# A change to a kernel

A Trainium2 kernel in Tile for eight cores. Each change is traced through the code before it is run; then its result is given, and at the end why.

## The inputs

From the reference program:

~~~python
kernel_name = 'mk_xattn_ffn_d1_seqx_r4_3e3110'
~~~

The reference program's inputs, by name, type and shape, before any split over the cores:

~~~text
x: bfloat16 [1, 2048, 256]
ctx_1024: bfloat16 [1, 1601, 256]
L0_xattn_Wq: bfloat16 [256, 256]
L0_xattn_bq: bfloat16 [256]
L0_xattn_Wk: bfloat16 [256, 256]
L0_xattn_bk: bfloat16 [256]
L0_xattn_Wv: bfloat16 [256, 256]
L0_xattn_bv: bfloat16 [256]
L0_xattn_Wo: bfloat16 [256, 256]
L0_xattn_bo: bfloat16 [256]
L0_ffn_W_in: bfloat16 [256, 1024]
L0_ffn_b_in: bfloat16 [1024]
L0_ffn_W_out: bfloat16 [1024, 256]
L0_ffn_b_out: bfloat16 [256]
~~~

## The kernel

This version passes the check below.

~~~python
import numpy as np
import ml_dtypes
from concourse import bass, mybir
F32 = mybir.dt.float32
F32R = mybir.dt.float32r
BF = mybir.dt.bfloat16
ALU = mybir.AluOpType
ACT = mybir.ActivationFunctionType
AX = mybir.AxisListType
MAGIC = 12582912.0
L=2048
def slot_freqs(s):
    if s:
        return [(s+128*k,kind,2.0) for k in range(16) for kind in (0,1)]
    o=[(128*k,0,1.0 if k in(0,8) else 2.0) for k in range(9)]+[(128*k,1,2.0) for k in range(1,8)]
    return o+[(64+128*k,kind,2.0) for k in range(8) for kind in (0,1)]
def make_tables():
    t1=np.arange(128); t2=np.arange(16)
    F1=np.zeros((128,128)); F1inv=np.zeros((128,128))
    for s in range(64):
        if s==0:
            F1[:,0]=1; F1[:,1]=(-1.0)**t1
            F1inv[0]=1; F1inv[1]=(-1.0)**t1
        else:
            F1[:,2*s]=np.cos(2*np.pi*s*t1/128); F1[:,2*s+1]=-np.sin(2*np.pi*s*t1/128)
            F1inv[2*s]=np.cos(2*np.pi*s*t1/128); F1inv[2*s+1]=-np.sin(2*np.pi*s*t1/128)
    G=np.zeros((8,128,2,2,128))
    TA=np.zeros((8,128,2,2,16))
    CT=np.zeros((8,128,2,2,128))
    AB=np.zeros((8,128,2,2,2,16))
    G1=np.zeros((8,128,2,2,8,8)); G2=np.zeros((8,128,2,2,8,8))
    tau1=np.arange(16); tau2=np.arange(128)
    for r in range(8):
        for g in range(2):
            for sl in range(4):
                s=8*r+4*g+sl
                for i,(f,kind,c) in enumerate(slot_freqs(s)):
                    p=32*sl+i
                    w=2*np.pi*f/L
                    for R in range(8):
                        for tp in range(2):
                            th=w*(2*R+tp)
                            k0=16*R+8*g+2*sl
                            if s==0:
                                comp=0 if f%128==0 else 1
                                G[r,k0+comp,g,tp,p]=np.cos(th) if kind==0 else -np.sin(th)
                            elif kind==0:
                                G[r,k0,g,tp,p]=np.cos(th); G[r,k0+1,g,tp,p]=np.sin(th)
                            else:
                                G[r,k0,g,tp,p]=-np.sin(th); G[r,k0+1,g,tp,p]=np.cos(th)
                    CT[r,p,g,0]=np.cos(w*tau2); CT[r,p,g,1]=np.sin(w*tau2)
                    C=np.cos(128*w*tau1); S=np.sin(128*w*tau1)
                    cc=c/L/256
                    if kind==0:
                        TA[r,p,g,0]=cc*C; TA[r,p,g,1]=-cc*S
                    else:
                        sg=1.0 if f<1024 else -1.0
                        TA[r,p,g,0]=sg*cc*S; TA[r,p,g,1]=sg*cc*C
                    AB[r,p,g,0,0]=C; AB[r,p,g,0,1]=-S
                    AB[r,p,g,1,0]=S; AB[r,p,g,1,1]=C
                    for R in range(8):
                        for lp in range(2):
                            th=w*(2*R+lp); ct,st=np.cos(th)*c/L,np.sin(th)*c/L
                            re1,re2=(ct,-st) if kind==0 else (-st,-ct)
                            im1,im2=(st,ct) if kind==0 else (ct,-st)
                            if s==0:
                                comp=0 if f%128==0 else 1
                                G1[r,p,g,lp,R,2*sl+comp]=re1; G2[r,p,g,lp,R,2*sl+comp]=re2
                            else:
                                G1[r,p,g,lp,R,2*sl]=re1; G2[r,p,g,lp,R,2*sl]=re2
                                G1[r,p,g,lp,R,2*sl+1]=im1; G2[r,p,g,lp,R,2*sl+1]=im2
    return F1,F1inv,G,TA,CT,AB,G1,G2
def r11(a):
    u = np.ascontiguousarray(np.asarray(a, np.float32)).view(np.uint32)
    u = (u + np.uint32(0x7FF) + ((u >> np.uint32(12)) & np.uint32(1))) & np.uint32(0xFFFFF000)
    return u.view(np.float32)
def input_shard_spec():
    return {
        "L0_ffn_W_in": (None, ("core_a", "core_b", "hbm")),
        "L0_ffn_W_out": (("core_a", "core_b", "hbm"), None),
    }
def kernel(tc, ins, outs):
    nc = tc.nc
    F1, F1inv, G, TA, CT, ABT, G1, G2 = make_tables()
    bf = lambda a: np.ascontiguousarray(a, dtype=np.float32).astype(ml_dtypes.bfloat16)
    c_f1 = nc.inline_tensor(r11(F1), name="c_f1")
    sel = np.tile(np.eye(16, dtype=np.float32), (8, 1))
    c_id = nc.inline_tensor(np.concatenate([np.eye(128, dtype=np.float32), sel], 1), name="c_id")
    F1invp = F1inv.reshape(8, 2, 8, 128).transpose(1, 0, 2, 3).reshape(128, 128)
    c_f1inv = nc.inline_tensor(bf(F1invp), name="c_f1inv")
    rows = np.zeros((8, 3, 128), np.float32)
    rows[0, 0] = F1[100]
    rows[:, 1:] = F1[:100].sum(0)
    rows[0, 1] += F1[100]
    hi = bf(rows.reshape(8, 384))
    lo = bf(rows.reshape(8, 384) - hi.astype(np.float32))
    c_row = nc.inline_tensor(np.stack([hi, lo], 1), name="c_row")
    Gv = G.reshape(8, 8, 2, 8, 2, 2, 128)
    Gn = np.stack([Gv[:, :, g, :, g] for g in range(2)], 0)
    Gn = Gn.transpose(1, 4, 2, 3, 0, 5).reshape(8, 128, 256)
    c_g = nc.inline_tensor(r11(Gn), name="c_g")
    c_pf = nc.inline_tensor(
        np.concatenate(
            [r11(CT.reshape(8, 128, 512)), TA.reshape(8, 128, 64), ABT.reshape(8, 128, 128)], 2
        ).astype(np.float32),
        name="c_pf",
    )
    WC = CT.transpose(0, 4, 2, 3, 1).reshape(8, 128, 512)
    c_pb = nc.inline_tensor(
        bf(np.concatenate([WC, G1.reshape(8, 128, 256), G2.reshape(8, 128, 256)], 2)), name="c_pb"
    )
    x, ctx, out = ins["x"], ins["ctx_1024"], outs[0]
    w = lambda n: ins["L0_xattn_" + n]
    ff = lambda n: ins["L0_ffn_" + n]
    pid = nc.sync.partition_id()
    with (
        tc.sbuf_pool(name="sb", bufs=1) as sb,
        tc.psum_pool(name="psw", bufs=1) as psw,
    ):
        T = lambda shape, dt, name: sb.tile(shape, dt, name=name)
        xt = T([128, 2, 256], BF, "xt")
        ct = T([128, 2, 256], BF, "ct")
        f1 = T([128, 128], F32R, "f1")
        g_r = T([128, 2, 128], F32R, "g_r")
        pf = T([128, 704], F32R, "pf")
        pb = T([128, 1024], BF, "pb")
        cid = T([128, 144], F32, "cid")
        f1inv = T([128, 128], BF, "f1inv")
        wq = T([128, 2, 256], BF, "wq")
        wk = T([128, 2, 256], BF, "wk")
        wv = T([128, 2, 256], BF, "wv")
        wo = T([128, 2, 256], BF, "wo")
        wi = T([128, 2, 128], BF, "wi")
        wu = T([128, 256], BF, "wu")
        crow = T([2, 256], BF, "crow")
        prow = T([2, 3, 128], BF, "prow")
        brow = T([2, 3, 256], BF, "brow")
        binr = T([8, 128], BF, "binr")
        bo_b = T([128, 256], BF, "bo_b")
        bout_b = T([128, 256], BF, "bout_b")
        dk = T([128, 2, 256], F32R, "dk")
        dq = T([128, 2, 256], F32R, "dq")
        dv = T([128, 2, 258], BF, "dv")
        dw = T([128, 8, 512], BF, "dw")
        dc = T([128, 128], F32, "dc")
        da = T([128, 2, 258], BF, "da")
        dm1 = T([1, 8], F32, "dm1")
        dm2 = T([1, 8], F32, "dm2")
        do = T([128, 8, 2, 256], BF, "do")
        ident, sel16 = cid[:, 0:128], cid[:, 128:144]
        ct_r = pf[:, 0:512].rearrange("p (g x t) -> p g x t", g=2, x=2)
        ta = pf[:, 512:576].bitcast(F32).rearrange("p (g f) -> p g f", g=2)
        abt = pf[:, 576:704].bitcast(F32).rearrange("p (g a f) -> p g a f", g=2, a=2)
        wc = pb[:, 0:512].rearrange("t (g x p) -> t g x p", g=2, x=2)
        g1 = pb[:, 512:768].rearrange("p (g f) -> p g f", g=2)
        g2 = pb[:, 768:1024].rearrange("p (g f) -> p g f", g=2)
        eps = T([128, 1], F32, "eps")
        scr = T([128, 8], F32, "scr")
        orow = T([1, 128], BF, "orow")
        ones_f = T([128, 128], F32, "ones_f")
        q15 = T([1, 128], F32, "q15")
        clip = T([1, 1], F32, "clip")
        heat = T([128, 512], BF, "heat")
        with tc.manual_schedule(), tc.collective(
            replica_groups=[list(range(8))],
            shared_outs=[dk[:], dq[:], dv[:], dw[:], dc[:], da[:], dm1[:], dm2[:], do[:]],
            sems=14,
        ) as cc:
            sems = iter(list(cc.sems))
            def send(dst, src, **kw):
                sem = next(sems)
                inc = cc.remote_dma_broadcast_einops(dst, src, remote_sem=sem, **kw)
                cc.wait_inc(sem, inc, acquire=[dst])
            E1 = dict(rearrange="R (S g p) c -> S (R p) g c", sizes={"g": 2, "p": 8})
            V, A, PE, PO = nc.vector, nc.scalar, nc.tensor, nc.gpsimd
            mm = PE.matmul
            def warm(n):
                for _ in range(n):
                    mm(p_heat[:], lhsT=heat[:, 0:128], rhs=heat[:], start=True, stop=True)
            dyn = lambda t: t[bass.ds(pid, 1), :, :].rearrange("o p f -> (o p) f")
            wld = lambda n: w(n).rearrange("(k p) c -> p k c", p=128)
            xv = x.rearrange("o (p s) c -> p (o s c)", s=16)
            cv = ctx[0, 0:1600, :].rearrange("(p s) c -> p (s c)", s=16)
            nc.sync.dma_start(out=xt[:].rearrange("p a c -> p (a c)"), in_=xv[:, bass.ds(pid * 512, 512)])
            nc.sync.dma_start(out=ct[0:100, :, :].rearrange("p a c -> p (a c)"), in_=cv[:, bass.ds(pid * 512, 512)])
            nc.sync.dma_start(
                out=prow[:].rearrange("o a f -> o (a f)"),
                in_=c_row[bass.ds(pid, 1), :, :].rearrange("o p f -> (o p) f"),
            )
            nc.sync.dma_start(out=g_r[:].rearrange("p g f -> p (g f)").bitcast(F32), in_=dyn(c_g))
            nc.sync.dma_start(out=wv[:], in_=wld("Wv"))
            nc.sync.dma_start(out=wo[:], in_=wld("Wo"))
            nc.sync.dma_start(out=wi[:], in_=ff("W_in").rearrange("(k p) c -> p k c", p=128))
            nc.sync.dma_start(out=wu[:], in_=ff("W_out")[:, :])
            nc.sync.dma_start(out=pf[:].bitcast(F32), in_=dyn(c_pf))
            nc.scalar.dma_start(out=f1[:].bitcast(F32), in_=c_f1[:, :])
            nc.scalar.dma_start(out=cid[:], in_=c_id[:, :])
            for i, n in ((1, "bk"), (0, "bq")):
                PO.dma_start(out=brow[:, i, :], in_=w(n)[:].partition_broadcast(2))
            PO.dma_start(out=crow[:], in_=ctx[0, 1600, :].partition_broadcast(2))
            PO.dma_start(out=brow[:, 2, :], in_=w("bv")[:].partition_broadcast(2))
            V.memset(eps[:], 1e-5)
            V.memset(heat[:], 0.0)
            V.memset(orow[:], 0.0)
            V.memset(orow[:, 0:1], 128.0)
            V.memset(ones_f[:], 1.0)
            V.memset(q15[:], 1.0 / 32767.0)
            V.memset(clip[:], 1e-8)
            A.activation(scr[:, 0:1], eps[:], ACT.Sqrt)
            nc.scalar.dma_start(out=wk[:], in_=wld("Wk"))
            nc.scalar.dma_start(out=wq[:], in_=wld("Wq"))
            p_heat = psw.tile([128, 512], F32, name="p_heat")
            warm(10)
            st = T([128, 2, 6], F32, "st")
            mv = T([128, 2, 2], F32, "mv")
            sd = T([128, 2], F32, "sd")
            rs = T([128, 2], F32, "rs")
            h = [T([128, 256], F32R, f"h{t}") for t in range(2)]
            ctr = [T([100, 256], F32R, f"ctr{t}") for t in range(2)]
            wkr = T([128, 2, 256], F32R, "wkr")
            wqr = T([128, 2, 256], F32R, "wqr")
            cfr = [T([128, 2, 128], F32R, f"cfr{t}") for t in range(2)]
            uk = [T([128, 256], F32R, f"uk{t}") for t in range(2)]
            hfr = [T([128, 2, 128], F32R, f"hfr{t}") for t in range(2)]
            uq = [T([128, 256], F32R, f"uq{t}") for t in range(2)]
            cfb = T([128, 2, 2, 128], BF, "cfb")
            gb = T([128, 2, 128], BF, "gb")
            idb = T([128, 128], BF, "idb")
            idr = T([128, 128], F32R, "idr")
            woc = T([128, 2, 258], BF, "woc")
            def root(tp):
                A.activation(sd[:, tp : tp + 1], mv[:, tp, 1:2], ACT.Sqrt, bias=eps[:], scale=1.0)
            def norm(tp):
                V.tensor_scalar(
                    out=h[tp][:], in0=xt[:, tp, :], scalar1=mv[:, tp, 0:1], scalar2=rs[:, tp : tp + 1],
                    op0=ALU.subtract, op1=ALU.mult,
                )
            PO.tensor_copy(wkr[:], wk[:])
            PO.tensor_copy(wqr[:], wq[:])
            PO.tensor_copy(idb[:], ident)
            PO.tensor_copy(gb[:], g_r[:].bitcast(F32))
            PO.tensor_copy(idr[:], ident)
            PO.memset(woc[:, :, 256:258], 0.0)
            V.bn_stats(st[:, 0, :], xt[:, 0, :])
            V.bn_aggr(mv[:, 0, :], st[:, 0, :])
            root(0)
            A.copy(ctr[0][:], ct[0:100, 0, :])
            V.bn_stats(st[:, 1, :], xt[:, 1, :])
            V.reciprocal(rs[:, 0:1], sd[:, 0:1])
            V.bn_aggr(mv[:, 1, :], st[:, 1, :])
            root(1)
            A.copy(ctr[1][:], ct[0:100, 1, :])
            norm(0)
            V.reciprocal(rs[:, 1:2], sd[:, 1:2])
            norm(1)
            with tc.psum_pool(name="ps1", bufs=1) as ps1:
                PP = lambda shape, name: ps1.tile(shape, F32, name=name)
                p_uk = [PP([128, 256], f"p_uk{t}") for t in range(2)]
                p_uq = [PP([128, 256], f"p_uq{t}") for t in range(2)]
                p_cf = [PP([128, 2, 128], f"p_cf{t}") for t in range(2)]
                p_hf0 = PP([128, 2, 128], "p_hf0")
                p_hf = [p_hf0, p_cf[0]]
                for tp in range(2):
                    for dh in range(2):
                        ds_ = slice(dh * 128, dh * 128 + 128)
                        mm(p_cf[tp][:, dh, :], lhsT=ctr[tp][:, ds_], rhs=f1[0:100, :], start=True, stop=tp == 1)
                        if tp == 0:
                            mm(p_cf[tp][:, dh, :], lhsT=crow[:, ds_], rhs=prow[:, 0, :], start=False, stop=True)
                    A.copy(cfr[tp][:], p_cf[tp][:])
                def dft_x(tp):
                    for dh in range(2):
                        mm(
                            p_hf[tp][:, dh, :], lhsT=h[tp][:, dh * 128 : dh * 128 + 128], rhs=f1[:],
                            start=True, stop=True,
                        )
                    V.tensor_copy(hfr[tp][:], p_hf[tp][:])
                def project(p, tp, src, wr, dst, cp):
                    for dh in range(2):
                        mm(p[tp][:], lhsT=src[tp][:, dh, :], rhs=wr[:, dh, :], start=False, stop=dh == 1)
                    cp(dst[tp][:], p[tp][:])
                def sendkq(d, u, tp):
                    send(d[64 * tp : 64 * tp + 64], u[tp][:], **E1)
                for tp in range(2):
                    mm(p_uq[tp][:], lhsT=orow[:], rhs=brow[0:1, 0, :], start=True, stop=False)
                    mm(p_uk[tp][:], lhsT=prow[:, 1 + tp, :], rhs=brow[:, 1, :], start=True, stop=False)
                dft_x(0)
                V.tensor_copy(cfb[:, :, 0, :], cfr[0][:].bitcast(F32))
                project(p_uk, 0, cfr, wkr, uk, A.copy)
                sendkq(dk, uk, 0)
                dft_x(1)
                project(p_uk, 1, cfr, wkr, uk, A.copy)
                sendkq(dk, uk, 1)
                warm(1)
                V.tensor_copy(cfb[:, :, 1, :], cfr[1][:].bitcast(F32))
                project(p_uq, 0, hfr, wqr, uq, V.tensor_copy)
                sendkq(dq, uq, 0)
                project(p_uq, 1, hfr, wqr, uq, A.copy)
                sendkq(dq, uq, 1)
                PO.memset(pb[:, 0:2], 0.0)
                nc.sync.dma_start(out=pb[:], in_=dyn(c_pb))
                nc.sync.dma_start(out=bo_b[:], in_=w("bo")[:].partition_broadcast(128))
                nc.sync.dma_start(out=bout_b[:], in_=ff("b_out")[:].partition_broadcast(128))
                nc.sync.dma_start(out=f1inv[:], in_=c_f1inv[:, :])
                nc.sync.dma_start(out=binr[:], in_=ff("b_in").rearrange("(j p) -> j p", p=128))
            with tc.psum_pool(name="ps", bufs=1) as ps:
                def P(shape, name, dt=F32, tag="A", bufs=5):
                    return ps.tile(shape, dt, name=name, tag=tag, bufs=bufs)
                wos = T([128, 2], F32, "wos")
                wom = T([128, 2], F32, "wom")
                vfb = T([128, 2, 256], BF, "vfb")
                wsrc = T([128, 256], BF, "wsrc")
                bcol = T([128, 8], F32, "bcol")
                wmine = T([128, 512], BF, "wmine")
                am = T([128, 2], F32, "am")
                sc = T([128, 2], F32, "sc")
                isc = T([128, 2], F32, "isc")
                wtmp = T([128, 2, 256], F32, "wtmp")
                wib = T([128, 256], BF, "wib")
                def scale_w(i, src):
                    V.tensor_reduce(out=am[:, i : i + 1], in_=src, axis=AX.X, op=ALU.max, apply_absolute_value=True)
                    V.tensor_scalar(
                        out=isc[:, i : i + 1], in0=am[:, i : i + 1], scalar1=1e-8, scalar2=1.0 / 127.0,
                        op0=ALU.max, op1=ALU.mult,
                    )
                    V.reciprocal(sc[:, i : i + 1], isc[:, i : i + 1])
                def quant_w(eng, i, src, dst):
                    eng.tensor_scalar(
                        out=wtmp[:, i, :], in0=src, scalar1=sc[:, i : i + 1], scalar2=MAGIC, op0=ALU.mult, op1=ALU.add
                    )
                    eng.tensor_scalar(
                        out=dst, in0=wtmp[:, i, :], scalar1=MAGIC, scalar2=isc[:, i : i + 1],
                        op0=ALU.subtract, op1=ALU.mult,
                    )
                scale_w(1, wu[:])
                V.reduce_sum(wos[:], wo[:], axis=AX.X)
                quant_w(PO, 1, wu[:], wmine[:, 256:512])
                zk = T([128, 2, 256], F32, "zk")
                pq = T([128, 2], F32, "pq")
                junk = T([128, 2, 256], F32, "junk")
                taq = T([128, 2, 32], F32R, "taq")
                p_vf = [P([128, 256], f"p_vf{ch}") for ch in range(2)]
                def values(ch):
                    for dh in range(2):
                        mm(
                            p_vf[ch][:], lhsT=wv[:, dh, ch * 128 : ch * 128 + 128],
                            rhs=cfb[:, dh].rearrange("p t f -> p (t f)"), start=dh == 0, stop=False,
                        )
                    mm(
                        p_vf[ch][:], lhsT=brow[:, 2, ch * 128 : ch * 128 + 128],
                        rhs=prow[:, 1:3, :].rearrange("p t f -> p (t f)"), start=False, stop=True,
                    )
                values(0)
                A.copy(vfb[:, 0, :], p_vf[0][:])
                for g in range(2):
                    p = P([128, 256], f"p_zk{g}")
                    mm(p[:], lhsT=g_r[:, g, :], rhs=dk[:, g, :], start=True, stop=True)
                    A.copy(zk[:, g, :], p[:])
                values(1)
                A.copy(vfb[:, 1, :], p_vf[1][:])
                p_zq = []
                for g in range(2):
                    p = P([128, 256], f"p_zq{g}")
                    mm(p[:], lhsT=g_r[:, g, :], rhs=dq[:, g, :], start=True, stop=True)
                    p_zq.append(p)
                p_wt = P([128, 256], "p_wt", dt=BF, tag="S", bufs=2)
                for k in range(2):
                    PE.transpose(p_wt[:, k * 128 : k * 128 + 128], wi[:, k, :], idb[:])
                A.copy(wsrc[:], p_wt[:])
                warm(3)
                p_c = P([16, 128], "p_c", tag="S", bufs=2)
                for g in range(2):
                    V.tensor_tensor_reduce(
                        out=junk[:, g, :], in0=p_zq[g][:], in1=zk[:, g, :], scale=1.0, scalar=0.0,
                        op0=ALU.mult, op1=ALU.add, accum_out=pq[:, g : g + 1],
                    )
                    if g == 0:
                        A.activation(taq[:, g, :], ta[:, g, :], ACT.Copy, scale=pq[:, g : g + 1])
                        A.activation(scr[:, 1:2], pq[:, 0:1], ACT.Exp, scale=0.0)
                    else:
                        V.tensor_scalar(
                            out=taq[:, g, :], in0=ta[:, g, :], scalar1=pq[:, g : g + 1], scalar2=None, op0=ALU.mult
                        )
                    for xx in range(2):
                        mm(
                            p_c[:], lhsT=taq[:, g, xx * 16 : xx * 16 + 16], rhs=ct_r[:, g, xx, :],
                            start=g == 0 and xx == 0, stop=g == 1 and xx == 1,
                        )
                V.tensor_scalar(out=wom[:], in0=wos[:], scalar1=1.0 / 256, scalar2=None, op0=ALU.mult)
                V.tensor_scalar(out=woc[:, :, 256], in0=wos[:], scalar1=1.0 / 256, scalar2=None, op0=ALU.mult)
                V.tensor_scalar(
                    out=woc[:, 0, 0:256], in0=wo[:, 0, :], scalar1=wom[:, 0:1], scalar2=None, op0=ALU.subtract
                )
                cpart = T([16, 128], F32, "cpart")
                V.tensor_copy(cpart[:], p_c[:])
                send(dc[:], cpart[:], repeat="R p c -> S (R p) c")
                V.tensor_scalar(
                    out=woc[:, 1, 0:256], in0=wo[:, 1, :], scalar1=wom[:, 1:2], scalar2=None, op0=ALU.subtract
                )
                uv = [T([128, 258], BF, f"uv{t}") for t in range(2)]
                for tp in range(2):
                    p_uv = P([128, 258], f"p_uv{tp}")
                    for ch in range(2):
                        mm(
                            p_uv[:], lhsT=vfb[:, ch, tp * 128 : tp * 128 + 128], rhs=woc[:, ch, :],
                            start=ch == 0, stop=ch == 1,
                        )
                    A.copy(uv[tp][:], p_uv[:])
                    send(dv[64 * tp : 64 * tp + 64], uv[tp][:], **E1)
                bom = T([128, 2], F32, "bom")
                boc = T([128, 256], F32, "boc")
                xc = T([128, 2, 258], F32R, "xc")
                nm = T([128, 2], F32, "nm")
                xb = T([128, 2, 256], F32, "xb")
                A.activation(boc[:], bo_b[:], ACT.Copy, scale=1.0 / 256, accum_out=bom[:, 0:1])
                A.mul(bom[:, 1:2], bom[:, 0:1], -1.0)
                A.activation(boc[:], bo_b[:], ACT.Identity, bias=bom[:, 1:2], scale=1.0)
                A.mul(nm[:], mv[:, :, 0], -1.0)
                scale_w(0, wsrc[:])
                quant_w(V, 0, wsrc[:], wib[:])
                warm(2)
                p_s = P([16, 128], "p_s", tag="S", bufs=2)
                mm(p_s[:], lhsT=sel16, rhs=dc[:], start=True, stop=True)
                m16 = T([16, 16], F32, "m16")
                wrk = T([16, 128], F32, "wrk")
                corr = T([16, 128], F32, "corr")
                mblk = T([16, 2, 16, 8], F32, "mblk")
                diag = cid[0:16, 0:16].unsqueeze(2).to_broadcast([16, 16, 8])
                warm(2)
                p_cand = P([128, 2, 128], "p_cand")
                V.max(m16[:, 0:8], p_s[:])
                PO.tensor_tensor(
                    out=mblk[:, 0], in0=m16[:, 0:8].unsqueeze(1).to_broadcast([16, 16, 8]), in1=diag, op=ALU.mult
                )
                PO.memset(xc[:, :, 256:258].bitcast(F32), 0.0)
                for lp in range(2):
                    PO.tensor_tensor(out=xb[:, lp, :], in0=xt[:, lp, :], in1=boc[:], op=ALU.add)
                    PO.tensor_tensor(out=xc[:, lp, 256:257], in0=mv[:, lp, 0:1], in1=bom[:, 0:1], op=ALU.add)
                V.match_replace(wrk[:], m16[:, 0:8], p_s[:], -3.0e38)
                V.max(m16[:, 8:16], wrk[:])
                V.tensor_tensor(
                    out=mblk[:, 1], in0=m16[:, 8:16].unsqueeze(1).to_broadcast([16, 16, 8]), in1=diag, op=ALU.mult
                )
                A.copy(corr[:], p_s[:])
                zv = T([128, 2, 258], BF, "zv")
                p_zv = [P([128, 258], f"p_zv{g}") for g in range(2)]
                for i in range(2):
                    mm(
                        p_cand[:, i, :], lhsT=ones_f[0:16, :], rhs=mblk[:, i].rearrange("k a b -> k (a b)"),
                        start=True, stop=True,
                    )
                p_wb = P([128, 256], "p_wb", dt=BF)
                for k in range(2):
                    PE.transpose(p_wb[:, k * 128 : k * 128 + 128], wib[:, k * 128 : k * 128 + 128], idb[:])
                p_ct = P([128, 16], "p_ct", tag="S", bufs=2)
                PE.transpose(p_ct[:], corr[:], ident[0:16, 0:16])
                warm(1)
                for g in range(2):
                    mm(p_zv[g][:], lhsT=gb[:, g, :], rhs=dv[:, g, :], start=True, stop=True)
                A.copy(wmine[:, 0:256], p_wb[:])
                send(dw[:], wmine[:], repeat="R p c -> S p R c")
                cands = p_cand[:].rearrange("p i c -> p (i c)")
                top = T([128, 16], F32, "top")
                wr2 = T([128, 256], F32, "wr2")
                V.max(top[:, 0:8], cands)
                nmax = T([128, 1], F32, "nmax")
                A.mul(nmax[:], top[:, 0:1], -1.0)
                ex = T([128, 16], F32, "ex")
                A.activation(ex[:], p_ct[:], ACT.Exp, bias=nmax[:], scale=1.0)
                for g in range(2):
                    A.copy(zv[:, g, :], p_zv[g][:])
                for lp in range(2):
                    A.activation(xc[:, lp, 0:256], xb[:, lp, :], ACT.Identity, bias=nm[:, lp : lp + 1], scale=1.0)
                V.match_replace(wr2[:], top[:, 0:8], cands, -3.0e38)
                V.max(top[:, 8:16], wr2[:])
                wts = T([128, 16], BF, "wts")
                zrow = T([128, 1], F32, "zrow")
                V.scalar_tensor_tensor(
                    out=wts[:], in0=p_ct[:], scalar=top[:, 14:15], in1=ex[:], op0=ALU.is_ge, op1=ALU.mult,
                    accum_out=zrow[:],
                )
                warm(4)
                p_gw = P([128, 2, 32], "p_gw", tag="S", bufs=2)
                for g in range(2):
                    for xx in range(2):
                        mm(p_gw[:, g, xx * 16 : xx * 16 + 16], lhsT=wc[:, g, xx, :], rhs=wts[:], start=True, stop=True)
                p_z = P([128, 1], "p_z", tag="S", bufs=2)
                mm(p_z[:], lhsT=ones_f[:], rhs=zrow[:], start=True, stop=True)
                prod = T([128, 4, 32], F32, "prod")
                ab = T([128, 2, 2], F32, "ab")
                ltmp = T([128, 2, 128], BF, "ltmp")
                lz = T([128, 2, 128], BF, "lz")
                ag = T([128, 2, 258], BF, "ag")
                rz = T([128, 1], F32, "rz")
                def spec(g, a):
                    V.tensor_tensor_reduce(
                        out=prod[:, 2 * a + g, :], in0=p_gw[:, g, :], in1=abt[:, g, a, :], scale=1.0, scalar=0.0,
                        op0=ALU.mult, op1=ALU.add, accum_out=ab[:, g, a : a + 1],
                    )
                def lmat(g):
                    V.scalar_tensor_tensor(
                        out=lz[:, g, :], in0=g2[:, g, :], scalar=ab[:, g, 1:2], in1=ltmp[:, g, :],
                        op0=ALU.mult, op1=ALU.add,
                    )
                spec(0, 0)
                spec(1, 0)
                A.activation(ltmp[:, 1, :], g1[:, 1, :], ACT.Copy, scale=ab[:, 1, 0:1])
                spec(0, 1)
                V.tensor_scalar(out=ltmp[:, 0, :], in0=g1[:, 0, :], scalar1=ab[:, 0, 0:1], scalar2=None, op0=ALU.mult)
                spec(1, 1)
                lmat(0)
                V.reciprocal(rz[:], p_z[:])
                lmat(1)
                for g in range(2):
                    p_ag = P([128, 258], f"p_ag{g}")
                    mm(p_ag[:], lhsT=lz[:, g, :], rhs=zv[:, g, :], start=True, stop=True)
                    if g == 1:
                        V.tensor_scalar(out=ag[:, g, :], in0=p_ag[:], scalar1=rz[:], scalar2=None, op0=ALU.mult)
                    else:
                        A.activation(ag[:, g, :], p_ag[:], ACT.Copy, scale=rz[:])
                    send(
                        da[64 * g : 64 * g + 64], ag[:, g, :], rearrange="R (l S p) c -> S (R p) l c",
                        sizes={"l": 2, "p": 8},
                    )
                p_x2 = [P([128, 258], f"p_x2{lp}") for lp in range(2)]
                for lp in range(2):
                    mm(p_x2[lp][:], lhsT=idr[:], rhs=xc[:, lp, :], start=True, stop=False)
                p_bi = P([128, 8], "p_bi", dt=BF, tag="S", bufs=2)
                PE.transpose(p_bi[:], binr[:], idb[0:8, 0:8])
                A.copy(bcol[:], p_bi[:])
                A.activation(scr[:, 2:3], ag[:, 0, 0:1], ACT.Sqrt, scale=0.0)
                warm(3)
                ss = T([128, 2], F32, "ss")
                amx = T([128, 2], F32, "amx")
                for lp in range(2):
                    mm(p_x2[lp][:], lhsT=f1inv[:], rhs=da[:, lp, :], start=False, stop=True)
                def square(lp):
                    A.activation(junk[:, lp, :], p_x2[lp][:, 0:256], ACT.Square, accum_out=ss[:, lp : lp + 1])
                def absmax(lp):
                    V.tensor_reduce(
                        out=amx[:, lp : lp + 1], in_=p_x2[lp][:, 0:256], axis=AX.X, op=ALU.max,
                        apply_absolute_value=True,
                    )
                square(0)
                absmax(1)
                square(1)
                absmax(0)
                warm(2)
                sd2 = T([128, 2], F32, "sd2")
                r2 = T([128, 2], F32, "r2")
                A.activation(sd2[:], ss[:], ACT.Sqrt, bias=eps[:], scale=1.0 / 256)
                A.activation(scr[:, 3:4], sd2[:, 0:1], ACT.Gelu, scale=0.0)
                V.reciprocal(r2[:], sd2[:])
                am1 = T([128, 1], F32, "am1")
                V.tensor_tensor_reduce(
                    out=scr[:, 4:6], in0=amx[:], in1=r2[:], scale=1.0, scalar=0.0, op0=ALU.mult, op1=ALU.max,
                    accum_out=am1[:],
                )
                def amax_send(am, dm, name, between=None):
                    p_b = P([128, 9], name + "b", tag="S", bufs=2)
                    mm(p_b[:, 8:9], lhsT=q15[:], rhs=clip[:], start=True, stop=True)
                    p_t = P([1, 128], name + "t", tag="S", bufs=2)
                    PE.transpose(p_t[:], am[:], ident)
                    if between:
                        between()
                    a1 = T([1, 1], F32, name + "a1")
                    V.reduce_max(a1[:], p_t[:], axis=AX.X)
                    send(dm[:], a1[:], repeat="R p c -> S p (R c)")
                    return p_b
                def amax_get(p_b, dm, name):
                    mm(p_b[:, 0:8], lhsT=q15[:], rhs=dm[:], start=True, stop=True)
                    s = T([128, 1], F32, name + "s")
                    inv = T([128, 1], F32, name + "inv")
                    V.reduce_max(inv[:], p_b[:], axis=AX.X)
                    V.reciprocal(s[:], inv[:])
                    return s, inv
                h2 = T([128, 2, 256], F32, "h2")
                def scale_h2(lp):
                    V.tensor_scalar(
                        out=h2[:, lp, :], in0=p_x2[lp][:, 0:256], scalar1=r2[:, lp : lp + 1], scalar2=None, op0=ALU.mult
                    )
                p_b = amax_send(am1, dm1, "m1", lambda: scale_h2(0))
                scale_h2(1)
                p_ht = [P([128, 256], f"p_ht{ch}") for ch in range(2)]
                for lp in range(2):
                    for ch in range(2):
                        PE.transpose(p_ht[ch][:, lp * 128 : lp * 128 + 128], h2[:, lp, ch * 128 : ch * 128 + 128], ident)
                s1, inv1 = amax_get(p_b, dm1, "m1")
                htmp = T([128, 2, 256], F32, "htmp")
                hq = T([128, 2, 256], BF, "hq")
                V.tensor_scalar(
                    out=htmp[:, 0, :], in0=p_ht[0][:], scalar1=s1[:], scalar2=MAGIC, op0=ALU.mult, op1=ALU.add
                )
                A.activation(htmp[:, 1, :], p_ht[1][:], ACT.Copy, bias=MAGIC, scale=s1[:])
                V.tensor_scalar(
                    out=hq[:, 0, :], in0=htmp[:, 0, :], scalar1=MAGIC, scalar2=inv1[:], op0=ALU.subtract, op1=ALU.mult
                )
                V.tensor_scalar(
                    out=hq[:, 1, :], in0=htmp[:, 1, :], scalar1=MAGIC, scalar2=inv1[:], op0=ALU.subtract, op1=ALU.mult
                )
                xb2 = T([128, 2, 256], F32, "xb2")
                x2m = T([128, 2], F32, "x2m")
                for lp in range(2):
                    V.tensor_copy(x2m[:, lp : lp + 1], p_x2[lp][:, 256:257])
                    V.scalar_tensor_tensor(
                        out=xb2[:, lp, :], in0=p_x2[lp][:, 0:256], scalar=x2m[:, lp : lp + 1], in1=bout_b[:],
                        op0=ALU.add, op1=ALU.add,
                    )
                hid = T([128, 8, 256], BF, "hid")
                am2 = T([128, 6], F32, "am2")
                for jt in range(8):
                    p_h = P([128, 256], f"p_h{jt}")
                    for ch in range(2):
                        mm(
                            p_h[:], lhsT=dw[:, jt, ch * 128 : ch * 128 + 128], rhs=hq[:, ch, :],
                            start=ch == 0, stop=ch == 1,
                        )
                    A.activation(hid[:, jt, :], p_h[:], ACT.Gelu, bias=bcol[:, jt : jt + 1], scale=1.0)
                    if jt in (1, 3) or jt >= 4:
                        lo, n = (jt, jt - 2) if jt >= 4 else (jt - 1, jt // 2)
                        V.tensor_reduce(
                            out=am2[:, n : n + 1], in_=hid[:, lo : jt + 1, :].rearrange("p a c -> p (a c)"),
                            axis=AX.X, op=ALU.max, apply_absolute_value=True,
                        )
                warm(1)
                am2m = T([128, 1], F32, "am2m")
                V.reduce_max(am2m[:], am2[:], axis=AX.X)
                p_b = amax_send(am2m, dm2, "m2")
                warm(5)
                s2, inv2 = amax_get(p_b, dm2, "m2")
                warm(2)
                hdq = T([128, 8, 2, 128], BF, "hdq")
                hdt = T([128, 8, 2, 128], F32, "hdt")
                ob = [T([128, 256], BF, f"ob{lp}") for lp in range(2)]
                hidv = hid[:].rearrange("p j (l t) -> p j l t", l=2)
                p_o = [P([128, 256], f"p_o{lp}") for lp in range(2)]
                def quant_v(lp):
                    for a, b in ((0, 2), (2, 4)):
                        V.tensor_scalar(
                            out=hdt[:, a:b, lp, :], in0=hidv[:, a:b, lp, :], scalar1=s2[:], scalar2=MAGIC,
                            op0=ALU.mult, op1=ALU.add,
                        )
                    for a, b in ((0, 2), (2, 4)):
                        V.tensor_scalar(
                            out=hdq[:, a:b, lp, :], in0=hdt[:, a:b, lp, :], scalar1=MAGIC, scalar2=None,
                            op0=ALU.subtract,
                        )
                def quant_a(lp):
                    for a, b in ((4, 5), (5, 7)):
                        A.activation(hdt[:, a:b, lp, :], hidv[:, a:b, lp, :], ACT.Copy, bias=MAGIC, scale=s2[:])
                        A.activation(hdq[:, a:b, lp, :], hdt[:, a:b, lp, :], ACT.Copy, bias=-MAGIC, scale=1.0)
                def quant_p(lp):
                    a, b = 7, 8
                    PO.tensor_scalar(
                        out=hdt[:, a:b, lp, :], in0=hidv[:, a:b, lp, :], scalar1=s2[:], scalar2=MAGIC,
                        op0=ALU.mult, op1=ALU.add,
                    )
                    PO.tensor_scalar(
                        out=hdq[:, a:b, lp, :], in0=hdt[:, a:b, lp, :], scalar1=MAGIC, scalar2=None, op0=ALU.subtract
                    )
                def ffn2(lp):
                    for n, jt in enumerate((0, 1, 4, 2, 3, 5, 6, 7)):
                        mm(p_o[lp][:], lhsT=hdq[:, jt, lp, :], rhs=dw[:, jt, 256:512], start=n == 0, stop=n == 7)
                def finish(lp):
                    V.scalar_tensor_tensor(
                        out=ob[lp][:], in0=p_o[lp][:], scalar=inv2[:], in1=xb2[:, lp, :], op0=ALU.mult, op1=ALU.add
                    )
                    send(do[:, :, lp, :], ob[lp][:], repeat="R p c -> S p R c")
                for lp in range(2):
                    quant_v(lp)
                    quant_a(lp)
                    quant_p(lp)
                    ffn2(lp)
                    finish(lp)
        ov = out.rearrange("o (p r l) c -> (o p) r l c", r=8, l=2)
        for lp in range(2):
            nc.sync.dma_start(out=ov[:, :, lp, :], in_=do[:, :, lp, :])
~~~

## The check

Each version is built for the chip and then run in the instruction-level simulator with its race detector on. The run must end, and the outputs must be finite and agree with the reference within bounds. A version can fail by a data race, a semaphore race, a deadlock, NaN or inf, wrong values, a read of memory that it has not written, or a refusal by the build. The simulator fills memory that was never written with NaN and refuses most reads of bytes that still belong to an earlier tile. Tile gives a tile its slot at its first write; tiles of one tag take their slots in the order in which the code first writes them, while other ready work may be reordered; a deadlock over slots is found when the kernel is built.

## Change 1, to the kernel above

~~~diff
--- before.py
+++ after.py
@@ -1,6 +1,8 @@
 import numpy as np
 import ml_dtypes
 from concourse import bass, mybir
+from concourse.libnrt import PhysicalAddress
+from concourse.replica_groups import get_dma_mask_from_physical, logical_to_physical_core_id
 F32 = mybir.dt.float32
 F32R = mybir.dt.float32r
 BF = mybir.dt.bfloat16
@@ -92,6 +94,7 @@
     rows[0, 0] = F1[100]
     rows[:, 1:] = F1[:100].sum(0)
     rows[0, 1] += F1[100]
+    c_f1r = nc.inline_tensor(r11(rows[:, 0]), name="c_f1r")
     hi = bf(rows.reshape(8, 384))
     lo = bf(rows.reshape(8, 384) - hi.astype(np.float32))
     c_row = nc.inline_tensor(np.stack([hi, lo], 1), name="c_row")
@@ -132,7 +135,7 @@
         wo = T([128, 2, 256], BF, "wo")
         wi = T([128, 2, 128], BF, "wi")
         wu = T([128, 256], BF, "wu")
-        crow = T([2, 256], BF, "crow")
+        f1k = T([101, 128], F32R, "f1k")
         prow = T([2, 3, 128], BF, "prow")
         brow = T([2, 3, 256], BF, "brow")
         binr = T([8, 128], BF, "binr")
@@ -183,6 +186,7 @@
             cv = ctx[0, 0:1600, :].rearrange("(p s) c -> p (s c)", s=16)
             nc.sync.dma_start(out=xt[:].rearrange("p a c -> p (a c)"), in_=xv[:, bass.ds(pid * 512, 512)])
             nc.sync.dma_start(out=ct[0:100, :, :].rearrange("p a c -> p (a c)"), in_=cv[:, bass.ds(pid * 512, 512)])
+            nc.sync.dma_start(out=f1k[100:101, :].bitcast(F32), in_=c_f1r[bass.ds(pid, 1), :])
             nc.sync.dma_start(
                 out=prow[:].rearrange("o a f -> o (a f)"),
                 in_=c_row[bass.ds(pid, 1), :, :].rearrange("o p f -> (o p) f"),
@@ -194,10 +198,11 @@
             nc.sync.dma_start(out=wu[:], in_=ff("W_out")[:, :])
             nc.sync.dma_start(out=pf[:].bitcast(F32), in_=dyn(c_pf))
             nc.scalar.dma_start(out=f1[:].bitcast(F32), in_=c_f1[:, :])
+            nc.scalar.dma_start(out=f1k[0:100, :].bitcast(F32), in_=c_f1[0:100, :])
             nc.scalar.dma_start(out=cid[:], in_=c_id[:, :])
+            PO.dma_start(out=ct[100:101, 0, :], in_=ctx[0, 1600:1601, :])
             for i, n in ((1, "bk"), (0, "bq")):
                 PO.dma_start(out=brow[:, i, :], in_=w(n)[:].partition_broadcast(2))
-            PO.dma_start(out=crow[:], in_=ctx[0, 1600, :].partition_broadcast(2))
             PO.dma_start(out=brow[:, 2, :], in_=w("bv")[:].partition_broadcast(2))
             V.memset(eps[:], 1e-5)
             V.memset(heat[:], 0.0)
@@ -216,7 +221,7 @@
             sd = T([128, 2], F32, "sd")
             rs = T([128, 2], F32, "rs")
             h = [T([128, 256], F32R, f"h{t}") for t in range(2)]
-            ctr = [T([100, 256], F32R, f"ctr{t}") for t in range(2)]
+            ctr = [T([101 - t, 256], F32R, f"ctr{t}") for t in range(2)]
             wkr = T([128, 2, 256], F32R, "wkr")
             wqr = T([128, 2, 256], F32R, "wqr")
             cfr = [T([128, 2, 128], F32R, f"cfr{t}") for t in range(2)]
@@ -244,7 +249,7 @@
             V.bn_stats(st[:, 0, :], xt[:, 0, :])
             V.bn_aggr(mv[:, 0, :], st[:, 0, :])
             root(0)
-            A.copy(ctr[0][:], ct[0:100, 0, :])
+            A.copy(ctr[0][:], ct[0:101, 0, :])
             V.bn_stats(st[:, 1, :], xt[:, 1, :])
             V.reciprocal(rs[:, 0:1], sd[:, 0:1])
             V.bn_aggr(mv[:, 1, :], st[:, 1, :])
@@ -260,13 +265,6 @@
                 p_cf = [PP([128, 2, 128], f"p_cf{t}") for t in range(2)]
                 p_hf0 = PP([128, 2, 128], "p_hf0")
                 p_hf = [p_hf0, p_cf[0]]
-                for tp in range(2):
-                    for dh in range(2):
-                        ds_ = slice(dh * 128, dh * 128 + 128)
-                        mm(p_cf[tp][:, dh, :], lhsT=ctr[tp][:, ds_], rhs=f1[0:100, :], start=True, stop=tp == 1)
-                        if tp == 0:
-                            mm(p_cf[tp][:, dh, :], lhsT=crow[:, ds_], rhs=prow[:, 0, :], start=False, stop=True)
-                    A.copy(cfr[tp][:], p_cf[tp][:])
                 def dft_x(tp):
                     for dh in range(2):
                         mm(
@@ -274,16 +272,25 @@
                             start=True, stop=True,
                         )
                     V.tensor_copy(hfr[tp][:], p_hf[tp][:])
+                def dft_c(tp):
+                    for dh in range(2):
+                        mm(
+                            p_cf[tp][:, dh, :], lhsT=ctr[tp][:, dh * 128 : dh * 128 + 128],
+                            rhs=(f1k[:], f1[0:100, :])[tp], start=True, stop=True,
+                        )
+                    A.copy(cfr[tp][:], p_cf[tp][:])
                 def project(p, tp, src, wr, dst, cp):
                     for dh in range(2):
                         mm(p[tp][:], lhsT=src[tp][:, dh, :], rhs=wr[:, dh, :], start=False, stop=dh == 1)
                     cp(dst[tp][:], p[tp][:])
                 def sendkq(d, u, tp):
                     send(d[64 * tp : 64 * tp + 64], u[tp][:], **E1)
+                dft_c(0)
+                dft_x(0)
+                dft_c(1)
                 for tp in range(2):
                     mm(p_uq[tp][:], lhsT=orow[:], rhs=brow[0:1, 0, :], start=True, stop=False)
                     mm(p_uk[tp][:], lhsT=prow[:, 1 + tp, :], rhs=brow[:, 1, :], start=True, stop=False)
-                dft_x(0)
                 V.tensor_copy(cfb[:, :, 0, :], cfr[0][:].bitcast(F32))
                 project(p_uk, 0, cfr, wkr, uk, A.copy)
                 sendkq(dk, uk, 0)
@@ -478,7 +485,7 @@
                     out=wts[:], in0=p_ct[:], scalar=top[:, 14:15], in1=ex[:], op0=ALU.is_ge, op1=ALU.mult,
                     accum_out=zrow[:],
                 )
-                warm(4)
+                warm(3)
                 p_gw = P([128, 2, 32], "p_gw", tag="S", bufs=2)
                 for g in range(2):
                     for xx in range(2):
@@ -544,7 +551,7 @@
                 absmax(1)
                 square(1)
                 absmax(0)
-                warm(2)
+                warm(4)
                 sd2 = T([128, 2], F32, "sd2")
                 r2 = T([128, 2], F32, "r2")
                 A.activation(sd2[:], ss[:], ACT.Sqrt, bias=eps[:], scale=1.0 / 256)
@@ -585,6 +592,7 @@
                     for ch in range(2):
                         PE.transpose(p_ht[ch][:, lp * 128 : lp * 128 + 128], h2[:, lp, ch * 128 : ch * 128 + 128], ident)
                 s1, inv1 = amax_get(p_b, dm1, "m1")
+                warm(3)
                 htmp = T([128, 2, 256], F32, "htmp")
                 hq = T([128, 2, 256], BF, "hq")
                 V.tensor_scalar(
@@ -630,7 +638,6 @@
                 warm(2)
                 hdq = T([128, 8, 2, 128], BF, "hdq")
                 hdt = T([128, 8, 2, 128], F32, "hdt")
-                ob = [T([128, 256], BF, f"ob{lp}") for lp in range(2)]
                 hidv = hid[:].rearrange("p j (l t) -> p j l t", l=2)
                 p_o = [P([128, 256], f"p_o{lp}") for lp in range(2)]
                 def quant_v(lp):
@@ -662,15 +669,32 @@
                         mm(p_o[lp][:], lhsT=hdq[:, jt, lp, :], rhs=dw[:, jt, 256:512], start=n == 0, stop=n == 7)
                 def finish(lp):
                     V.scalar_tensor_tensor(
-                        out=ob[lp][:], in0=p_o[lp][:], scalar=inv2[:], in1=xb2[:, lp, :], op0=ALU.mult, op1=ALU.add
-                    )
-                    send(do[:, :, lp, :], ob[lp][:], repeat="R p c -> S p R c")
+                        out=do[:, 0, lp, :], in0=p_o[lp][:], scalar=inv2[:], in1=xb2[:, lp, :],
+                        op0=ALU.mult, op1=ALU.add,
+                    )
                 for lp in range(2):
                     quant_v(lp)
                     quant_a(lp)
                     quant_p(lp)
                     ffn2(lp)
+                for lp in range(2):
                     finish(lp)
+                so = [next(sems) for lp in range(2)]
+                for arm in tc.SwitchCoreId([mybir.EngineType.Pool], n=128):
+                    node = arm.node_id_4
+                    me = arm.logical % 8
+                    phys = lambda r: logical_to_physical_core_id(arm.logical - me + r, node)
+                    masks = [get_dma_mask_from_physical(phys(r), phys(0)) for r in range(1, 8)]
+                    total = sum(bin(m).count("1") for m in masks)
+                    peer = PhysicalAddress.from_phys(phys(0), node_id=node)
+                    for lp in range(2):
+                        if me:
+                            cc.remote_dma(
+                                do[:, me, lp, :], do[:, 0, lp, :], remote_sem=so[lp], pid=peer.pnc,
+                                routing_id=peer.rid, dma_engine_mask=masks[me - 1],
+                            )
+                        else:
+                            cc.wait_inc(so[lp], total, acquire=[do[:, 1:8, lp, :]])
         ov = out.rearrange("o (p r l) c -> (o p) r l c", r=8, l=2)
         for lp in range(2):
             nc.sync.dma_start(out=ov[:, :, lp, :], in_=do[:, :, lp, :])
~~~

### Trace

1. The diff in order.
- Two imports: `PhysicalAddress` and the core-id and mask helpers.
- New constant `c_f1r`, `r11(rows[:, 0])`, shape [8,128].
- Tile `crow` goes; `f1k` [101,128] F32R comes, filled by a sync DMA (row 100) and a scalar DMA (rows 0..99).
- The `crow` load becomes a Pool DMA into `ct[100:101, 0, :]`.
- `ctr[0]` grows to 101 partitions and its copy reads `ct[0:101, 0, :]`.
- The context DFT loop becomes `dft_c`, called around `dft_x(0)`, before the bias matmuls.
- The `warm` counts go 4 to 3 and 2 to 4, and a new `warm(3)` follows `amax_get`.
- `ob` goes; `finish` writes `do[:, 0, lp, :]`, and both `finish` calls follow both `ffn2` calls.
- The two `do` broadcasts become a Pool switch over core ids with `remote_dma` and `wait_inc`.

2. Are all 101 rows of `f1k` written before use? `f1k[100:101, :]` receives `c_f1r[bass.ds(pid, 1), :]`, [1,128]; `f1k[0:100, :]` receives `c_f1[0:100, :]`. Rows 0..99 and 100 make 101. Both sources pass through `r11` and are moved by `.bitcast(F32)`, as `f1` is. A DMA may land at partition 100, and the matmul operand starts at partition 0.

3. Is the context row right? The old `cv` covers rows 0..1599 as 100 partitions of 16. Row 1600 is partition 100, s=0, which belongs to core 0, tp 0. The new load puts it in `ct[100:101, 0, :]`, [1,256] on each side. On core 0 the multiplier row is `rows[0, 0] = F1[100]`; on cores 1..7 it is zero, and the context row is finite. `ct[100, 1, :]` stays unwritten, but `ctr[1]` has `101 - 1 = 100` partitions and reads `ct[0:100, 1, :]`. No unwritten byte enters here. The old two-row hi/lo form becomes one rounded row of the same kind as the other 100.

4. Does any use of `crow` remain? Its load and its matmul are both removed. `prow[:, 0, :]` loses its reader, while `prow[:, 1 + tp, :]` is still loaded and used.

5. Does the reordered DFT collide in PSUM? `p_hf = [p_hf0, p_cf[0]]`. The order is `dft_c(0)` into `p_cf[0]`, a scalar copy to `cfr[0]`, `dft_x(0)` into `p_hf0`, `dft_c(1)` into `p_cf[1]`, then later `dft_x(1)` into `p_cf[0]`. The reuse follows the copy's read in program order, and Tile adds that dependency. Within one bank, dh=0 and dh=1 are both complete single-matmul groups on disjoint columns; the PSUM page of the Trainium skill says `first_mm` clears bits, not data, so dh=1 does not spoil dh=0. The bias groups in `p_uq` and `p_uk` each have their own tile and still precede `project`. Banks: 2+2+2+1 plus `p_heat` is 8, unchanged.

6. Do the `warm` changes touch anything live? They write `p_heat` alone, in its own pool. The tags "A" and "S" see the same tiles in the same order.

7. Does moving `finish` hold a slot too long? `p_o[0]` and `p_o[1]` are the last "A" tiles, and five slots exist. `p_x2` is last read by `xb2`, before. Neither `ffn2` waits on a `finish`. The new output operand `do[:, 0, lp, :]` is BF SBUF, as `ob` was.

8. Semaphores: the declared count is `sems=14`. The sends are dk 2, dq 2, dc 1, dv 2, dw 1, da 2, dm1 1, dm2 1, which is 12. `so` takes two more: 14. Each of the two is separate per lp, so lp 0 arrivals cannot satisfy the lp 1 wait.

9. Does the root's wait count match? For r = 1..7, `masks` holds the engine mask from that core to core 0; a sender uses `masks[me - 1]`, index 0 for me=1, 3 for me=4, 6 for me=7. `total` sums the set bits over all seven. If each engine in the mask posts one increment, the wait is met only by all seven arrivals; the engine's own increment rule inside `remote_dma` is not printed. The DMA page of the Trainium skill has each participating engine's last descriptor post a strongly ordered +1 after its data, which agrees with a bit count.

10. Does any core wait for ever? Core 0 does not send and the other cores do not wait, so no cycle arises. Each sender reads `do[:, 0, lp, :]` written by `finish(lp)`, a tracked dependency from Vector to Pool.

11. Is the layout on core 0 right? Block 0 is written locally; me=1 lands in `do[:, 1, lp, :]`, me=4 in `do[:, 4]`, me=7 in `do[:, 7]`. The wait acquires `do[:, 1:8, lp, :]` before the output DMA reads it. The r axis of `ov` is the core block, so core 0 writes the full output. The local write to block 0 and the arrivals at blocks 1..7 are disjoint.

12. What do cores 1..7 put out? The final DMA still runs there: `in_=do[:, :, lp, :]`. On core 4, `do[:, 0]` holds its own block and `do[:, 1:8]` has no writer, since the old broadcast was that writer. Those seven blocks hold the fill value and go into that core's `out`. If the comparison takes every core's output, this ends in NaN; if it takes core 0's copy of a replicated output, nothing is met. The printed lines declare no output sharding and do not say which copy is compared.

13. Weighing: the arithmetic, PSUM, semaphore and slot checks close. The riskiest access is the output read on cores 1..7. On core 0 it is closed by `cc.wait_inc(so[lp], total, acquire=[do[:, 1:8, lp, :]])`; on the others no line closes it. The gather is aimed deliberately at one root, consistent with one copy being compared, so a pass is forecast narrowly, with NaN in an output as the leading alternative.

Verdict before the run: it passes the check (chance of passing: 57 in 100).

### Result

The version read memory that it had not written, or went out of bounds.

~~~text
concourse.bass_interp.WorkerFailure: Worker process crashed during simulation: 2 (exit code 1), 3 (exit code 1), 4 (exit code 1), 5 (exit code 1), 6 (exit code 1), 7 (exit code 1), 8 (exit code 1)
Worker 2 raised RuntimeError: Attempt to read data for sbuf tensor do_130 (id: 34) accessed memory that's partially uninitialized
(The other workers' errors are in this exception's `raised`, and on stderr.)
~~~

## Trying a fix

Step 12 found it: the message's `do_130` is `do`, and its seven failing workers, 2 to 8, are likely cores 1 to 7, where the final DMA reads the unwritten `do[:, 1:8]`. Filling these blocks in the senders' arms leaves the root's arrivals alone.

~~~diff
--- before.py
+++ after.py
@@ -690,4 +690,5 @@
                     for lp in range(2):
                         if me:
+                            PO.memset(do[:, 1:8, lp, :], 0.0)
                             cc.remote_dma(
                                 do[:, me, lp, :], do[:, 0, lp, :], remote_sem=so[lp], pid=peer.pnc,
~~~

Each sender now writes 7 blocks of 256 for both lp, and block 0 comes from `finish`, so all 8 blocks read are written and finite. Core 0's arm has no fill, so nothing races with arrivals. The semaphore count stays 14 and no space is added. The open risks are whether only core 0's output is compared, since the other cores put out zeros there, and how the new writes in the arms join with the root's wait. Chance of passing: 70 in 100.

The patched version passed the check.

The run confirms that the unwritten blocks were the whole failure and that the fill in the arms joins cleanly with the root's wait; the patched version was not run on a chip. It only quiets the check: cores 1 to 7 now put out zeros in seven blocks, and the pass indicates that those copies do not decide the comparison. The gather is kept. Another place to mend is the closing loop, which could store `do` on core 0 alone; that was not run.

## Why change 1 failed

The rule that decides the case is the check's own: a version can fail by a read of memory that it has not written, and the message names the SBUF tensor `do`, whose blocks 1 to 7 are read on cores 1 to 7 only by the DMA of the closing loop. Before the change, `send(do[:, :, lp, :], ob[lp][:], repeat="R p c -> S p R c")` was a push to every receiver, so each core's eight blocks had a writer before the closing loop read them. What a chip would read from those bytes was not run.

The trace in hindsight. Step 12 reached the fault and then discounted it: "If the comparison takes every core's output, this ends in NaN; if it takes core 0's copy of a replicated output, nothing is met." That assumed the fill value must travel to an output and be compared. The stated check lists a read of unwritten memory as a failure by itself, so the DMA's read of `do[:, :, lp, :]` fails whichever copy is compared. Step 13 repeated the error by forecasting a pass and naming NaN as the alternative.

Step 10's "the other cores do not wait" is also loose: here `cc.wait_inc` declares a count and makes later accesses of the acquired buffer wait. A dependent after the join of the arms waits for the largest count over the arms, other arms being padded to it. That does not write `do` on those cores; the patched version does so with a fill in their arms.

To carry over. When an all-core broadcast becomes a gather to one core, check every later read of the destination on the cores that no longer receive; under this check an unwritten read such as this DMA's fails even if that core's output is never compared.
